# A change to a kernel

A Trainium2 kernel in raw Bass. Each change is traced through the code before it is run; then its result is given, and at the end why.

## The inputs

From the reference program:

~~~python
kernel_name = 'mk_pixart_resid_d2_seqx_r8_7ea5da'
~~~

The reference program's inputs, by name, type and shape:

~~~text
x: float32 [2, 512, 128]
cond_1024: float32 [2, 128]
ctx_1024: float32 [2, 77, 128]
mask_BxS_bf0: bool [2, 512]
mask_BxS2_bf0: bool [2, 77]
L0_xcond_attn1_wq: float32 [128, 1024]
L0_xcond_attn1_wk: float32 [128, 1024]
L0_xcond_attn1_wv: float32 [128, 1024]
L0_xcond_attn1_wo: float32 [1024, 128]
L0_xcond_attn1_bo: float32 [128]
L0_xcond_attn2_wq: float32 [128, 1024]
L0_xcond_attn2_wk: float32 [128, 1024]
L0_xcond_attn2_wv: float32 [128, 1024]
L0_xcond_attn2_wo: float32 [1024, 128]
L0_xcond_attn2_bo: float32 [128]
L0_xcond_ff_w1: float32 [128, 1024]
L0_xcond_ff_b1: float32 [1024]
L0_xcond_ff_w2: float32 [512, 128]
L0_xcond_ff_b2: float32 [128]
L0_xcond_norm1_w: float32 [128, 256]
L0_xcond_norm1_b: float32 [256]
L0_xcond_norm2_w: float32 [128, 256]
L0_xcond_norm2_b: float32 [256]
L0_xcond_norm3_w: float32 [128, 256]
L0_xcond_norm3_b: float32 [256]
L0_ffn_positions: int32 [128]
L0_ffn_theta: float32 [32]
L0_ffn_gamma1: float32 [128]
L0_ffn_gamma2: float32 [128]
L0_ffn_q_w: float32 [128, 1024]
L0_ffn_q_b: float32 [1024]
L0_ffn_k_w: float32 [128, 1024]
L0_ffn_k_b: float32 [1024]
L0_ffn_v_w: float32 [128, 1024]
L0_ffn_v_b: float32 [1024]
L0_ffn_o_w: float32 [1024, 128]
L0_ffn_o_b: float32 [128]
L0_ffn_router_w: float32 [128, 31]
L0_ffn_router_b: float32 [31]
L0_ffn_sh_w1: float32 [128, 128]
L0_ffn_sh_b1: float32 [128]
L0_ffn_sh_w2: float32 [128, 128]
L0_ffn_sh_b2: float32 [128]
L0_ffn_re_w1: float32 [31, 128, 128]
L0_ffn_re_b1: float32 [31, 128]
L0_ffn_re_w2: float32 [31, 128, 128]
L0_ffn_re_b2: float32 [31, 128]
L1_xcond_n1_w: float32 [6, 256, 128]
L1_xcond_n1_b: float32 [6, 256]
L1_xcond_n2_w: float32 [6, 256, 128]
L1_xcond_n2_b: float32 [6, 256]
L1_xcond_n3_w: float32 [6, 256, 128]
L1_xcond_n3_b: float32 [6, 256]
L1_xcond_qkv_w: float32 [6, 384, 128]
L1_xcond_so_w: float32 [6, 128, 128]
L1_xcond_cq_w: float32 [6, 128, 128]
L1_xcond_ck_w: float32 [6, 128, 128]
L1_xcond_cv_w: float32 [6, 128, 128]
L1_xcond_co_w: float32 [6, 128, 128]
L1_xcond_f1_w: float32 [6, 512, 128]
L1_xcond_f1_b: float32 [6, 512]
L1_xcond_f2_w: float32 [6, 128, 512]
L1_xcond_f2_b: float32 [6, 128]
L1_ffn_gate_w: float32 [64, 128]
L1_ffn_gate_bias: float32 [64]
L1_ffn_We_gate: float32 [64, 128, 64]
L1_ffn_We_up: float32 [64, 128, 64]
L1_ffn_We_down: float32 [64, 64, 128]
L1_ffn_Ws_gate: float32 [128, 64]
L1_ffn_Ws_up: float32 [128, 64]
L1_ffn_Ws_down: float32 [64, 128]
~~~

## The kernel

This version passes the check below. Parts that the changes do not touch are left out, as marked.

~~~python
from contextlib import ExitStack
import numpy as np
import concourse.bass as bass
from concourse import mybir
ALU = mybir.AluOpType
ACT = mybir.ActivationFunctionType
AX = mybir.AxisListType
F32 = mybir.dt.float32
BF16 = mybir.dt.bfloat16
I32 = mybir.dt.int32
U8 = mybir.dt.uint8
P = 128
B = 2
S = 512
TB = S // P
T = B * TB
CTX = 77
H = 16
DH = 64
PAIRS = H // 2
LAYERS = 6
HD = 8
# ... lines 23 to 29 stand in the diff
E_R = 31
EW = 2 * P + 1
TOPK_PAD = 40
E_D = 64
F_D = 64
G_D = 8
PAIR_D = E_D // 2
class Chain:
    def __init__(self, eng, sem):
        self.eng, self.sem, self.base, self.n = eng, sem, 0, 0
    def step(self, ins):
        ins.then_inc(self.sem, 1)
        self.n += 1
        return ins
    def after(self, ins):
        self.step(ins)
        self.eng.wait_ge(self.sem, self.base + self.n)
# ... lines 47 to 53 left out
def rstd_steps(c, dve, m, n, rms):
# ... lines 55 to 57 left out
    for _ in range(3):
# ... lines 59 to 73 left out
    for _ in range(3):
# ... lines 75 to 78 left out
def norm_steps(c, dve, m, src, dst, n, rms=False, row=None, apart=None):
    if apart:
        dve.sem_inc(apart, 1)
# ... lines 82 to 84 left out
    if apart:
        dve.sem_inc(apart, 1)
# ... lines 87 to 97 left out
    for bank in banks:
# ... lines 99 to 102 left out
def build(nc, a, debug=None):
    ctx = ExitStack()
    with ctx:
        def sb(name, shape, dt=F32):
            return ctx.enter_context(nc.sbuf_tensor(name, shape, dt))
        taken = []
        def sem(name):
            taken.append(nc.alloc_semaphore(name=name))
            return taken[-1]
# ... lines 112 to 116 left out
        m.sb, m.sem = sb, sem
        m.x = sb("x", [P, T, P])
        m.y = sb("y", [P, T, P])
        m.xn = sb("xn", [P, T, P])
        m.hT = sb("hT", [P, B, S])
        m.st = sb("st", [P, T, 6])
        m.mv = sb("mv", [P, T, 2])
        m.lnv = sb("lnv", [P, T])
        m.lnt = sb("lnt", [P, T])
        m.lnu = sb("lnu", [P, T])
        m.rs = sb("rs", [P, T])
# ... lines 128 to 135 left out
        m.ps = ctx.enter_context(nc.psum_tensor("ps", [P, 8, 512], F32))
        m.big = sb("big", [P, E_MOE * EW])
        m.pair = sb("pair", [P, 4 * S])
        m.cn = sb("cn", [P, T * P])
# ... lines 140 to 144 left out
        e.gates = m.cn[:, 0:T * E_MOE].rearrange("p (t e) -> p t e", e=E_MOE)
        e.b2 = m.cn[0:E_MOE, T * E_MOE:T * E_MOE + P]
        e.rw, e.rb = sb("rw", [P, E_R]), sb("rb", [P, E_R])
        with nc.sbuf_tensor("B_cos", [P, S], F32) as m.cos, nc.sbuf_tensor("B_sin", [P, S], F32) as m.sin, \
# ... lines 149 to 155 stand in the diff
                return finish(nc, a, m)
            stage_b(nc, a, m, e)
        next_stage()
        if debug == "B":
# ... lines 160 to 163 left out
def finish(nc, a, m):
    stored = m.sem("stored")
    with nc.Block() as block:
        @block.sync
        def _(sp):
            sp.dma_start(a["out"].rearrange("(t p) d -> p t d", p=P), m.x[:]).then_inc(stored, 16)
            sp.wait_ge(stored, 16)
# ... lines 171 to 181 left out
class Opening:
    def __init__(self, m, a, loads):
        self.m, self.a, self.loads = m, a, loads
        self.tables_loaded, self.x_loaded, self.cond_loaded, self.rows_loaded, self.ctx_loaded, self.ident_set, \
            self.ident_made, self.emb_done, self.order, self.aff_ready, self.reduced, self.zeroed, \
            self.masked, self.row_order = \
            (m.sem("start_" + s) for s in ("tables_loaded", "x_loaded", "cond_loaded", "rows_loaded", "ctx_loaded",
                                           "ident_set", "ident_made", "emb_done", "order", "aff_ready", "reduced",
                                           "zeroed", "masked", "row_order"))
        self.angle_chain = Chain(None, self.reduced)
        self.inner = [Norm(m, f"A0n{b}", b, src=m.x, dst=m.y) for b in range(B)]
# ... lines 193 to 197 left out
    def sync(self, sp):
# ... lines 199 to 203 left out
        sp.dma_start(m.theta[:], a["theta"]).then_inc(self.tables_loaded, 16)
# ... lines 205 to 240 left out
    def vector(self, dve):
# ... lines 242 to 253 left out
        dve.sem_inc(self.aff_ready, 1)
# ... lines 255 to 299 left out
def norm_block(nc, m, name, k=None, first=None, add_row=None, rms_row=None, to_y=False,
               first_only=False, loads=None, later=None):
    order = m.sem(name + "_order")
    xn_ready, turned, hT_ready = m.sem(name + "_xn"), m.sem(name + "_turned"), m.sem(name + "_hT")
    emb_done, tables = m.sem(name + "_emb"), m.sem(name + "_tables")
    with nc.Block() as block:
# ... lines 306 to 308 left out
        def _(dve):
            c = Chain(dve, order)
            if first:
                norm_steps(c, dve, m, lambda t: m.x[:, t, :], lambda t: m.y[:, t, :], T)
            row = None if rms_row is None else m.rows[:, rms_row, :]
            source = m.x if first_only else m.y
            norm_steps(c, dve, m, lambda t: source[:, t, :], lambda t: m.xn[:, t, :], T, rms_row is not None, row)
            dve.sem_inc(xn_ready, 1)
            if later is not None:
                dve.wait_ge(emb_done, 1)
                set_affine(c, dve, m, m.normb, 3, 18)
            if to_y:
                c.after(dve.tensor_copy(m.y[:], m.xn[:]))
            if add_row is not None:
                c.after(dve.tensor_tensor(m.y[:], m.y[:],
                                          m.rows[:, add_row:add_row + 1, :].broadcast_to([P, T, P]), ALU.add))
        @block.tensor
        def _(pe):
            if later is not None:
                embed(pe, m, later, 18, emb_done)
            pe.wait_ge(xn_ready, 1)
            for b in range(B):
                for t in range(TB):
                    last = pe.transpose(m.ps[:, b, t * P:(t + 1) * P], m.xn[:, b * TB + t, :], m.ident[:])
                last.then_inc(turned, 1)
        @block.scalar
        def _(act):
            if later is not None:
                act.activation(m.sin[:], m.sin[:], ACT.Sin).then_inc(tables, 1)
                act.activation(m.cos[:], m.cos[:], ACT.Sin).then_inc(tables, 1)
                act.wait_ge(tables, 2)
                act.activation(m.sin[:], m.sin[:], ACT.Copy, scale=m.theta[:, 1:2]).then_inc(tables, 1)
                act.activation(m.cosq, m.cos[:], ACT.Copy, scale=0.125).then_inc(tables, 1)
                act.wait_ge(tables, 4)
                act.activation(m.sinq, m.sin[:], ACT.Copy, scale=0.125).then_inc(tables, 1)
            for b in range(B):
                act.wait_ge(turned, b + 1)
                if k is None:
                    act.activation(m.hT[:, b, :], m.ps[:, b, :], ACT.Copy).then_inc(hT_ready, 1)
                else:
                    act.activation(m.hT[:, b, :], m.ps[:, b, :], ACT.Identity, bias=m.aff[:, k, 1, b:b + 1],
                                   scale=m.aff[:, k, 0, b:b + 1]).then_inc(hT_ready, 1)
class Norm:
    def __init__(self, m, name, b, k=None, rms_row=None, add_row=None, src=None, dst=None):
        self.m, self.b, self.k, self.rms_row, self.add_row = m, b, k, rms_row, add_row
        self.src, self.dst = m.y if src is None else src, m.xn if dst is None else dst
        self.order, self.xn_ready, self.turned, self.hT_ready = \
            (m.sem(f"{name}_{s}") for s in ("order", "xn_ready", "turned", "hT_ready"))
# ... lines 357 to 366 left out
    def root(self, dve, part):
        m, c = self.m, self.c
        if part == 0:
            seed_steps(c, dve, m, TB, self.rms_row is not None)
# ... lines 371 to 375 left out
    def apply(self, dve):
        m, b, c = self.m, self.b, self.c
        for t in range(TB):
            k = b * TB + t
            if self.rms_row is not None:
                ins = dve.scalar_tensor_tensor(self.dst[:, k, :], self.src[:, k, :], m.rs[:, t:t + 1], m.rows[:, self.rms_row, :],
                                               ALU.mult, ALU.mult)
            else:
                ins = dve.tensor_scalar(self.dst[:, k, :], self.src[:, k, :], m.mv[:, t, 0:1], m.rs[:, t:t + 1],
                                        ALU.subtract, ALU.mult)
            c.after(ins) if t == TB - 1 else c.step(ins)
        dve.sem_inc(self.xn_ready, 1)
        if self.add_row is not None:
# ... lines 389 to 396 left out
    def copy(self, act, source):
        m, b, k = self.m, self.b, self.k
        if k is None:
            return act.activation(m.hT[:, b, :], source, ACT.Copy)
        return act.activation(m.hT[:, b, :], source, ACT.Identity, bias=m.aff[:, k, 1, b:b + 1],
                              scale=m.aff[:, k, 0, b:b + 1])
# ... lines 403 to 409 stand in the diff
    ring = Mem()
# ... lines 411 to 417 stand in the diff
    S_BANK, PV_BANK, RING = 0, 6, (4, 5, 7)
    keys = lambda t: (t + 1) * P if causal else S
# ... lines 420 to 428 stand in the diff
            return [(("p", i, 0), (0, 1))]
        return [(("p", i, 0), (0,)), (("p", i, 1), (1,))]
    def arrived(eng, key):
        bank, use = place[key]
        eng.wait_ge(filled[bank], use)
        return bank
    def drained(eng, key):
        bank, use = place[key]
        eng.wait_ge(emptied[bank], use)
    ring.arrived, ring.drained = arrived, drained
    with nc.sbuf_tensor(name + "_q", [P, 3, S], F32) as qT, \
            nc.sbuf_tensor(name + "_k", [P, 3, S], F32) as kT, \
            nc.sbuf_tensor(name + "_rot", [P, 2, 2, S], F32) as rot, \
            nc.sbuf_tensor(name + "_v", [P, 4, TB, P], F32) as v, \
            nc.sbuf_tensor(name + "_nm", [P, 2, 2], F32) as nm, \
            nc.sbuf_tensor(name + "_sums", [P, 2, 2], F32) as sums, \
            nc.sbuf_tensor(name + "_inv", [P, 2, 2], F32) as inv, \
            nc.sbuf_tensor(name + "_p", [P, 2, 2, S], F32) as prob, \
            nc.sbuf_tensor(name + "_pT", [P, 2, TB, 2, S], F32) as probT, \
            nc.sbuf_tensor(name + "_cT", [P, 2, S], F32) as cT, nc.Block() as block:
        if opening is not None:
            opening.memory(rot[:].rearrange("p i r s -> p (i r s)"))
            block.sync(opening.sync)
        if opening is not None or rope is not None:
            @block.gpsimd
            def _(pool):
                if opening is not None:
                    opening.gpsimd(pool)
                    opening.masks(pool)
# ... lines 458 to 468 stand in the diff
            weight = lambda n, col: w[:, n % PAIRS, col:col + P]
            uses, turns, begun = dict.fromkeys(RING, 0), [], []
            def fill(key):
                bank = RING[len(turns) % len(RING)]
# ... lines 473 to 479 left out
            def project(n, what):
                if n not in begun:
                    begun.append(n)
                    for (first, _), loaded in zip(W_PARTS, w_loaded):
                        if first == n:
                            pe.wait_ge(loaded, 16)
                    if n == PAIRS and opening is not None:
                        drained(pe, "turn_norm")
                bank = fill((what, n))
                if what == "v":
                    for t in range(TB):
                        last = pe.matmul(ps[:, bank, t * P:(t + 1) * P], lhsT=hT(n)[:, t * P:(t + 1) * P],
                                         rhs=weight(n, WV), start=True, stop=True)
                else:
                    last = pe.matmul(ps[:, bank, :], lhsT=weight(n, column[what]), rhs=hT(n), start=True, stop=True)
                last.then_inc(filled[bank], 1)
            def scores(i):
                n, t = divmod(i, TB)
                if t == 0:
                    if rope is None:
                        drained(pe, ("q", n))
                        drained(pe, ("k", n))
                    else:
                        pe.wait_ge(q_ready, n + 1)
                        pe.wait_ge(k_ready, n + 1)
# ... lines 505 to 507 left out
                for h in range(2):
                    last = pe.matmul(ps[:, first + h, 0:keys(t)], lhsT=qT[half(h), n % 3, t * P:(t + 1) * P],
                                     rhs=kT[half(h), n % 3, 0:keys(t)], start=True, stop=not causal)
                if causal:
# ... lines 512 to 514 left out
                last.then_inc(s_done, 1)
            def turn(i):
                n, t = divmod(i, TB)
                pe.wait_ge(p_ready, 2 * (i + 1))
                for key, heads in turned(i):
                    bank = fill(key)
                    for j, h in enumerate(heads):
# ... lines 522 to 526 left out
            def weigh(n, kt):
                if kt == 0:
                    drained(pe, ("v", n))
                    for t in (TB - 2, TB - 1):
                        for key, _ in turned(n * TB + t):
# ... lines 532 to 535 left out
                for h in range(2):
                    last = pe.matmul(ps[half(h), PV_BANK, q0:S], lhsT=v[:, n % 4, kt, half(h)],
                                     rhs=probT[:, n % 2, kt, h, q0:S], start=kt == 0, stop=kt == TB - 1)
                last.then_inc(pv_done, 1)
            def project_out(n):
                pe.wait_ge(cT_ready, n + 1)
                bank = fill(("out", n))
                for t in range(TB):
                    last = pe.matmul(ps[:, bank, t * P:(t + 1) * P], lhsT=cT[:, n % 2, t * P:(t + 1) * P],
                                     rhs=weight(n, WO), start=True, stop=True)
# ... lines 546 to 557 stand in the diff
                if i + 2 < STEPS:
                    scores(i + 2)
# ... lines 560 to 568 stand in the diff
                    bank = fill("turn_norm")
                    opening.outer[1].turn(pe, ps[:, bank, :]).then_inc(filled[bank], 1)
                if tail is not None:
                    tail.tensor(pe, n, t, ring)
            project_out(N - 2)
            for kt in range(TB):
                weigh(N - 1, kt)
            project_out(N - 1)
        @block.scalar
        def _(act):
            def copy_v(n):
                bank = arrived(act, ("v", n))
                if n >= 4:
# ... lines 582 to 587 stand in the diff
                if i >= 2:
                    for key, _ in turned(i - 2):
                        arrived(act, key)
                for h in range(2):
                    act.activation(prob[:, i % 2, h, 0:keys(t)], ps[:, S_BANK + 2 * (i % 2) + h, 0:keys(t)], ACT.Exp,
                                   bias=nm[:, i % 2, h:h + 1], accum_out=sums[:, i % 2, h:h + 1]).then_inc(exp_done, 1)
            def copy_turned(i):
                n, t = divmod(i, TB)
# ... lines 596 to 603 left out
            def copy_context(n):
# ... lines 605 to 607 left out
                if rope is None:
                    ins = act.activation(cT[:, n % 2, :], ps[:, PV_BANK, :], ACT.Copy)
                else:
                    ins = act.activation(cT[:, n % 2, :], ps[:, PV_BANK, :], ACT.Identity,
                                         bias=bias[:, n % PAIRS, BIAS_V:BIAS_V + 1])
# ... lines 613 to 626 stand in the diff
                if i + 2 < STEPS:
                    exps(i + 2)
                if opening is not None and (n, t) == (PAIRS - 4, 3):
                    bank = arrived(act, "turn_norm")
                    opening.outer[1].copy(act, ps[:, bank, :]).then_inc(emptied[bank], 1)
                if tail is not None:
                    tail.scalar(act, n, t, ring)
            copy_context(N - 2)
            copy_context(N - 1)
        @block.vector
        def _(dve):
            c = Chain(dve, inverted)
            if opening is not None:
                opening.vector(dve)
            def copy_qk(n, i):
                bank = arrived(dve, ("qk"[i], n))
                if n >= 3:
                    dve.wait_ge(s_done, (n - 2) * TB)
                if i == 0:
                    ins = dve.tensor_scalar(qT[:, n % 3, :], ps[:, bank, :], SCALE, None, ALU.mult)
# ... lines 647 to 665 stand in the diff
                dve.wait_ge(s_done, i + 1)
                dve.tensor_reduce(nm[:, i % 2, :], ps[:, first:first + 2, 0:keys(t)], AX.X, ALU.max, negate=True)\
                    .then_inc(max_done, 1)
            def weights(i):
                n, t = divmod(i, TB)
# ... lines 671 to 675 left out
            def add_out(n):
                bank = arrived(dve, ("out", n))
                if n % PAIRS:
                    drained(dve, ("out", n - 1))
                b = n // PAIRS
# ... lines 681 to 698 stand in the diff
                    weights(i + 1)
                if t == 0 and n >= 3:
                    add_out(n - 3)
                    if n - 3 == PAIRS - 1 and tail is not None:
                        drained(dve, ("out", PAIRS - 1))
                if opening is not None:
# ... lines 705 to 707 left out
                if tail is not None:
                    tail.vector(dve, n, t, ring)
            for n in range(N - 3, N):
                add_out(n)
def cross_attention_block(nc, m, name, w, w_loaded, out, head, tail):
    sem = lambda s: m.sem(f"{name}_{s}")
    ones_zeroed, consts_set = sem("ones_zeroed"), sem("consts_set")
    kp_done, vp_done, k_ready, v_ready = sem("kp_done"), sem("vp_done"), sem("k_ready"), sem("v_ready")
    q_done, q_ready, s_done, max_done, split_order = \
        (sem(s) for s in ("q_done", "q_ready", "s_done", "max_done", "split_order"))
    nm_ready, nm_turned, nmT_ready = sem("nm_ready"), sem("nm_turned"), sem("nmT_ready")
    st_done, exp_done, den_done, pv_done, inverted, cn_ready = \
        (sem(s) for s in ("st_done", "exp_done", "den_done", "pv_done", "inverted", "cn_ready"))
    out_done, oT_ready, o_turned, y_added = sem("out_done"), sem("oT_ready"), sem("o_turned"), sem("y_added")
    TAIL_ADDED = 1
    WQ, WK, WV, WO = (P * i for i in range(4))
    N = B * PAIRS
    SCALE = 0.125
    S_BANK, ST_BANK, PV_BANK, DEN_BANK, OUT_BANK, MISC = 0, 2, 4, 5, 6, 7
    CONSTS = 4
    half = lambda h: slice(DH * h, DH * (h + 1))
    ps = m.ps
    with nc.sbuf_tensor(name + "_q", [P, 3, S], F32) as qT, \
            nc.sbuf_tensor(name + "_k", [P, PAIRS, B, CTX], F32) as kT, \
            nc.sbuf_tensor(name + "_v", [CTX, B, PAIRS, P], F32) as v, \
            nc.sbuf_tensor(name + "_nm", [P, 2, 2, TB], F32) as nm, \
            nc.sbuf_tensor(name + "_nmp", [P, TB, P], BF16) as nmp, \
            nc.sbuf_tensor(name + "_nmT", [P, 2, S], BF16) as nmT, \
            nc.sbuf_tensor(name + "_ones2", [P, CTX], BF16) as ones2, \
            nc.sbuf_tensor(name + "_ones", [P, DH], F32) as ones, \
            nc.sbuf_tensor(name + "_p", [CTX, 2, 2, S], F32) as prob, \
            nc.sbuf_tensor(name + "_den", [P, S], F32) as den, \
            nc.sbuf_tensor(name + "_cn", [P, 2, S], F32) as cn, \
            nc.sbuf_tensor(name + "_oT", [P, S], F32) as oT, nc.Block() as block:
        @block.gpsimd
        def _(pool):
            pool.memset(ones2[:], 0.0).then_inc(ones_zeroed, 1)
            pool.memset(nmp[:], 0.0).then_inc(consts_set, 1)
            pool.memset(ones[:], 1.0).then_inc(consts_set, 1)
            pool.wait_ge(ones_zeroed, 1)
            pool.wait_ge(consts_set, 2)
            for h in range(2):
                pool.memset(ones2[DH * h:DH * h + 2, :], 1.0).then_inc(consts_set, 1)
                pool.wait_ge(consts_set, 3 + h)
        @block.tensor
        def _(pe):
            weight = lambda n, col: w[:, n % PAIRS, col:col + P]
            def queries(n):
                if n == 0:
                    pe.wait_ge(v_ready, 2 * B)
                elif n == 1:
                    pe.wait_ge(q_ready, 1)
# ... lines 760 to 763 left out
            def scores(n):
                b, p = divmod(n, PAIRS)
                pe.wait_ge(q_ready, n + 1)
# ... lines 767 to 773 left out
                last.then_inc(s_done, 1)
            def turn_max(n):
                pe.wait_ge(nm_ready, n + 1)
                pe.wait_ge(q_ready, min(n + 2, N))
# ... lines 778 to 822 left out
            for p in range(PAIRS):
                if p in (2, 4, 6):
                    pe.wait_ge(k_ready, p // 2)
# ... lines 826 to 829 left out
            for b in range(B):
                for q in range(2):
                    pe.matmul(ps[0:CTX, 4 + 2 * b + q, :], lhsT=m.ctxT[:, b, :],
                              rhs=w[:, 4 * q:4 * q + 4, WV:WV + P], start=True, stop=True).then_inc(vp_done, 1)
# ... lines 834 to 836 left out
            pe.wait_ge(k_ready, PAIRS // 2)
# ... lines 838 to 856 left out
            pe.wait_ge(max_done, N)
# ... lines 858 to 862 left out
        def _(act):
            def copy_q(n):
                act.wait_ge(q_done, n + 1)
                act.activation(qT[:, n % 3, :], ps[:, MISC, :], ACT.Copy).then_inc(q_ready, 1)
            def copy_max(n):
                act.wait_ge(nm_turned, n + 1)
                act.activation(nmT[:, n % 2, :], ps[:, MISC, 0:S // 2].bitcast(BF16), ACT.Copy).then_inc(nmT_ready, 1)
            def exps(n):
                act.wait_ge(st_done, n + 1)
                if n >= 2:
                    act.wait_ge(pv_done, n - 1)
                act.activation(prob[:, n % 2, :, :], ps[0:CTX, ST_BANK:ST_BANK + 2, :], ACT.Exp, scale=SCALE)\
                    .then_inc(exp_done, 1)
            def copy_out(b):
                act.wait_ge(out_done, (b + 1) * PAIRS)
                act.activation((oT, out)[b][:], ps[:, OUT_BANK, :], ACT.Copy).then_inc(oT_ready, 1)
            for b in range(B):
                for q in range(2):
                    act.wait_ge(vp_done, 2 * b + q + 1)
                    act.activation(v[:, b, 4 * q:4 * q + 4, :],
                                   ps[0:CTX, 4 + 2 * b + q, :].rearrange("p (k d) -> p k d", d=P), ACT.Copy)\
                        .then_inc(v_ready, 1)
            copy_q(0)
            copy_q(1)
            copy_max(0)
            for u in range(N):
                if u + 2 < N:
                    copy_q(u + 2)
                exps(u)
                if u + 1 < N:
                    copy_max(u + 1)
                if u == 2:
                    act.wait_ge(head.turned, 1)
                    head.copy(act, ps[:, OUT_BANK, :]).then_inc(head.hT_ready, 1)
                if u == PAIRS + 1:
                    copy_out(0)
            act.wait_ge(tail.turned, 1)
            tail.copy(act, ps[:, S_BANK, :]).then_inc(tail.hT_ready, 1)
            copy_out(1)
        @block.vector
        def _(dve):
            c = Chain(dve, split_order)
            def row_max(n):
                dve.wait_ge(s_done, n + 1)
# ... lines 907 to 931 left out
            for i in range(PAIRS // 2):
                dve.wait_ge(kp_done, i + 1)
                dve.tensor_copy(kT[:, 2 * i:2 * i + 2, :, :], ps[:, i % 2, 0:2 * B * CTX]
                                .rearrange("p (k b c) -> p k b c", k=2, b=B)).then_inc(k_ready, 1)
# ... lines 936 to 966 left out
def stage_a(nc, a, m):
    w1_loaded = [m.sem(f"A1_w_loaded{i}") for i in range(3)]
    w2_loaded = [m.sem(f"A2_w_loaded{i}") for i in range(3)]
    later_loaded = m.sem("later_loaded")
    C4 = 4
    sem = lambda s: m.sem("A3_" + s)
    loaded, g_done, a_done, gelu_done, u_ready, f_done, y_added = \
        (sem(s) for s in ("loaded", "g_done", "a_done", "gelu_done", "u_ready", "f_done", "y_added"))
    norm2 = [Norm(m, f"A2n{b}", b, k=1, add_row=R_BO2) for b in range(B)]
    norm3 = [Norm(m, f"A3n{b}", b, k=2, add_row=R_FB2) for b in range(B)]
    with nc.sbuf_tensor("A_out", [P, S], F32) as out, nc.sbuf_tensor("A3_w1", [P, 8 * P], F32) as w1, nc.sbuf_tensor("A3_b1", [P, 8], F32) as b1, \
            nc.sbuf_tensor("A3_w2", [P, C4, P], F32) as w2:
        with nc.sbuf_tensor("A1_w", [P, PAIRS, 4 * P], F32) as w_self, \
                nc.sbuf_tensor("A2_w", [P, PAIRS, 4 * P], F32) as w_cross:
            def loads(sp):
# ... lines 982 to 987 left out
                sp.dma_start(m.bias[:], a["B_bias"]).then_inc(later_loaded, 16)
# ... lines 989 to 1014 left out
def feed_forward_a(nc, m, w1, b1, w2, loaded, g_done, a_done, gelu_done, u_ready, f_done, y_added, later_loaded,
                   out, head):
    C4 = 4
    o_turned, out_added = m.sem("A3_o_turned"), m.sem("A3_out_added")
    with nc.sbuf_tensor("A3_g", [P, 2, S], F32) as g, nc.sbuf_tensor("A3_u", [P, B, C4, S], F32) as u, \
            nc.Block() as block:
        @block.sync
        def _(sp):
            sp.wait_ge(later_loaded, 32)
        @block.tensor
        def _(pe):
            for t in range(TB):
                last = pe.transpose(m.ps[:, 6, t * P:(t + 1) * P], out[:, t * P:(t + 1) * P], m.ident[:])
            last.then_inc(o_turned, 1)
            pe.wait_ge(loaded, 48)
            for b in range(B):
                if b:
                    pe.wait_ge(head.hT_ready, 1)
                for i in range(C4):
                    n = b * C4 + i
                    if n >= 2:
                        pe.wait_ge(gelu_done, n - 1)
                    pe.matmul(m.ps[:, n % 2, :], lhsT=w1[:, (C4 + i) * P:(C4 + i + 1) * P], rhs=m.hT[:, b, :],
                              start=True, stop=True).then_inc(g_done, 1)
                    if n >= 2:
                        pe.wait_ge(u_ready, n - 1)
                    pe.matmul(m.ps[:, 2 + n % 2, :], lhsT=w1[:, i * P:(i + 1) * P], rhs=m.hT[:, b, :],
                              start=True, stop=True).then_inc(a_done, 1)
                if b == 0:
                    head.turn(pe, m.ps[:, 7, :]).then_inc(head.turned, 1)
                for t in range(TB):
                    for i in range(C4):
                        if t == 0:
                            pe.wait_ge(u_ready, b * C4 + i + 1)
                        last = pe.matmul(m.ps[:, 4 + b, t * P:(t + 1) * P], lhsT=u[:, b, i, t * P:(t + 1) * P],
                                         rhs=w2[:, i, :], start=i == 0, stop=i == C4 - 1)
                last.then_inc(f_done, 1)
        @block.scalar
        def _(act):
            act.wait_ge(loaded, 48)
            for n in range(B * C4):
                act.wait_ge(g_done, n + 1)
                if n >= 2:
                    act.wait_ge(u_ready, n - 1)
                act.activation(g[:, n % 2, :], m.ps[:, n % 2, :], ACT.Gelu,
                               bias=b1[:, C4 + n % C4:C4 + n % C4 + 1]).then_inc(gelu_done, 1)
                if n == C4 - 1:
                    act.wait_ge(head.turned, 1)
                    head.copy(act, m.ps[:, 7, :]).then_inc(head.hT_ready, 1)
        @block.vector
        def _(dve):
            dve.wait_ge(o_turned, 1)
            y = m.y[:, TB:2 * TB, :]
            dve.tensor_tensor(y, y, m.ps[:, 6, :].rearrange("p (t d) -> p t d", t=TB), ALU.add).then_inc(out_added, 1)
            dve.wait_ge(out_added, 1)
            head.begin(dve)
            head.stats(dve)
            dve.wait_ge(loaded, 48)
            for b in range(B):
                for i in range(C4):
                    n = b * C4 + i
                    dve.wait_ge(gelu_done, n + 1)
                    dve.wait_ge(a_done, n + 1)
                    dve.scalar_tensor_tensor(u[:, b, i, :], m.ps[:, 2 + n % 2, :], b1[:, i:i + 1], g[:, n % 2, :],
                                             ALU.add, ALU.mult).then_inc(u_ready, 1)
                    if n < 2:
                        head.root(dve, 2 * n)
                        head.root(dve, 2 * n + 1)
                    if n == 2:
                        head.apply(dve)
            c = Chain(dve, y_added)
            for b in range(B):
                dve.wait_ge(f_done, b + 1)
                y, x = m.y[:, b * TB:(b + 1) * TB, :], m.x[:, b * TB:(b + 1) * TB, :]
                c.after(dve.tensor_tensor(y, y, m.ps[:, 4 + b, :].rearrange("p (t d) -> p t d", t=TB), ALU.add))
                c.after(dve.tensor_tensor(x, x, y, ALU.add))
B_CHUNK = 4
def stage_b(nc, a, m, e):
    w_loaded = m.sem("B_w_loaded")
    wa_loaded = [m.sem(f"B1_w_loaded{i}") for i in range(3)]
    def loads(sp):
        load_pairs(sp, wa, a["B_w"], wa_loaded)
        for i in range(E_MOE // B_CHUNK):
            part = slice(i * B_CHUNK, (i + 1) * B_CHUNK)
            sp.dma_start(e.w[:, part, :], a["B_ew"][part].rearrange("e p c -> p e c")).then_inc(w_loaded, 16)
# ... lines 1100 to 1106 stand in the diff
        tail = batch0_tail(m, e, Router(m, "B3", e, small, 0), w_loaded)
        self_attention_block(nc, m, "B1", wa, wa_loaded, rope=((m.cosq, m.sinq), (m.cos[:], m.sin[:])), bias=m.bias, tail=tail)
EXPERT_LOADS = E_MOE // B_CHUNK + 3
ROUTER_SMALL = TB * (E_R + 1 + 2 * TOPK_PAD + 8 + 1)
class Router(Norm):
    def __init__(self, m, name, e, small, b):
        super().__init__(m, name, b, rms_row=R_G2)
        self.e = e
        self.logits_done, self.l_ready, self.e_done, self.gates_ready, self.g_turned, self.gT_ready = \
            (m.sem(f"{name}_{s}") for s in ("logits_done", "l_ready", "e_done", "gates_ready", "g_turned", "gT_ready"))
# ... lines 1117 to 1163 left out
def batch0_tail(m, e, r, w_loaded):
    tail = Mem()
    ps = m.ps
# ... lines 1167 to 1184 left out
    def vector(dve, u, kt, ring):
# ... lines 1186 to 1193 left out
        if (u, kt) == (PAIRS + 5, 2):
# ... lines 1195 to 1197 left out
            dve.sem_inc(ring.emptied[bank], 1)
# ... lines 1199 to 1450 left out
        for half in range(2):
# ... lines 1452 to 1530 left out
def stage_c(nc, a, m, e_b):
    with ExitStack() as held:
# ... lines 1533 to 1539 left out
        cross.validc, cross.bias = sb("validc", [CTX, B]), sb("biasx", [CTX, B])
# ... lines 1541 to 1549 left out
        rot = first[:, 0:4 * S].rearrange("p (i k s) -> p i k s", i=2, k=2)
# ... lines 1551 to 1583 left out
        ps = m.ps
        SCALE = 1.0 / float(np.sqrt(np.float32(HD)))
        S_BANK, ST_BANK, PV_BANK, RING = 0, 2, 4, (5, 6, 7)
        (const_loaded, consts_made, consts_set, rows_ready, rows_stacked, w_loaded0, w_loaded1, filled0, filled1,
# ... lines 1588 to 1592 left out
         bias_added, seeded, cross_loaded, kc_ready, sel_made) = \
            (m.sem("C_" + n) for n in
# ... lines 1595 to 1602 left out
        (d_small, d_w_loaded0, d_w_loaded1, dn_ready, d_order, w_ready, gT_ready, sel_set, dsel_made, gate_done, up_done,
         wb_done, silu_done, mid_done, h_ready, down_done, acc_ready) = \
            (m.sem("D_" + n) for n in
# ... lines 1606 to 1608 left out
        y_added = m.sem("C_y_added")
# ... lines 1610 to 1615 left out
        emptied = {0: emptied0, 1: emptied1, 2: emptied2, 3: emptied3, 4: emptied4, 5: emptied5, 6: emptied6, 7: emptied7}
        place = {}
        def arrived(eng, key):
            bank, use = place[key]
            eng.wait_ge(filled[bank], use)
            return bank
        def drained(eng, key):
            bank, use = place[key]
            eng.wait_ge(emptied[bank], use)
# ... lines 1625 to 1635 left out
        with nc.Block() as block:
            @block.tensor
            def _(pe):
                uses, turns = dict.fromkeys(filled, 0), []
                def take(key, bank):
                    uses[bank] += 1
                    place[key] = bank, uses[bank]
                    if uses[bank] > 1:
                        pe.wait_ge(emptied[bank], uses[bank] - 1)
                    return bank
# ... lines 1646 to 1726 left out
                def project(key, n, norm, col):
                    drained(pe, norm)
                    bank = fill(key)
                    pe.matmul(ps[:, bank, :], lhsT=weight(n, col), rhs=hT[:], start=True, stop=True)\
                        .then_inc(filled[bank], 1)
# ... lines 1732 to 1887 left out
                def enter(b, e):
# ... lines 1889 to 1908 left out
                    if e:
# ... lines 1910 to 1915 left out
                        half, pair = divmod(e - 1, PAIR_D // 2)
# ... lines 1917 to 1988 left out
            def _(sp):
# ... lines 1990 to 1997 left out
                def stack(n, i, part):
                    dst = (qs, ks)[i]
                    for r, combo in enumerate(COMBOS):
                        if combo[i] == part:
                            sp.dma_start(dst[r:P:8, n % B, :, :], parts[:, i, part, :]).then_inc(stacked, 16)
# ... lines 2003 to 2068 left out
            def _(pool):
# ... lines 2070 to 2075 left out
                def step(n, s):
                    b, at = n % B, GPSIMD[n % B]
                    if s in at["ADD_K"]:
                        for r in range(2):
                            drained(pool, ("k", n, r))
                        pool.tensor_tensor(full[:, 1, :], rot[:, 1, 0, :], rot[:, 1, 1, :], ALU.add).then_inc(k_sum, 1)
# ... lines 2082 to 2110 left out
                def spread_gates():
# ... lines 2112 to 2114 left out
                    for part in range(3):
                        for half in range(2):
# ... lines 2117 to 2120 left out
                            pool.wait_ge(dsel_made, 2 * part + half + 1)
# ... lines 2122 to 2128 left out
            def _(act):
# ... lines 2130 to 2159 left out
                def step(n, s):
# ... lines 2161 to 2205 left out
                    for q in hits(at["EXP_X"], s):
# ... lines 2207 to 2210 left out
                        for r in range(4):
                            bank = arrived(act, ("stx", n, q, r))
                            act.activation(probx[:, q % 2, r, :], ps[0:CTX, bank, :], ACT.Exp,
                                           bias=cross.bias[:, b:b + 1], scale=SCALE).then_inc(emptied[bank], 1)
# ... lines 2215 to 2221 left out
                    for i in hits(at["GELU"], s):
                        bank = arrived(act, ("ff", n, i))
                        act.activation(u[:, i, :], ps[:, bank, :], ACT.Gelu,
                                       bias=w[:, layer(n) % 2, LB1 + i:LB1 + i + 1]).then_inc(emptied[bank], 1)
# ... lines 2226 to 2233 left out
                def expert(k):
# ... lines 2235 to 2237 left out
                    act.activation(e_b.h[:, k % 2, :], ps[:, bank, :], ACT.Gelu,
                                   bias=e_b.w[:, k % E_MOE, 2 * P:2 * P + 1]).then_inc(emptied[bank], 1)
# ... lines 2240 to 2275 left out
            def _(dve):
# ... lines 2277 to 2328 left out
                def step(n, s):
# ... lines 2330 to 2348 left out
                    if s in at["ADD_Q"]:
                        for r in range(2):
                            drained(dve, ("q", n, r))
                        dve.tensor_tensor(full[:, 0, :], rot[:, 0, 0, :], rot[:, 0, 1, :], ALU.add).then_inc(q_sum, 1)
# ... lines 2353 to 2525 left out
                def consts(i):
                    if i == 0:
# ... lines 2528 to 2532 left out
                        dve.sem_inc(rows_ready, 1)
# ... lines 2534 to 2537 left out
                    else:
# ... lines 2539 to 2545 left out
                        if i == CONST_PARTS - 1:
                            dve.sem_inc(consts_made, CONSTS_MADE)
                def apart(name, b, e):
# ... lines 2549 to 2558 left out
                    elif name == "shift_b":
                        bank = arrived(dve, ("logits_b", b))
                        rt.shift(dve, ps[:, bank, :])
                        dve.sem_inc(emptied[bank], 1)
# ... lines 2563 to 2582 left out
                    elif name == "norm":
# ... lines 2584 to 2588 left out
                        dve.sem_inc(dn_ready, 1)
# ... lines 2590 to 2595 left out
                    elif name == "step":
# ... lines 2597 to 2602 left out
                        if e == 0:
# ... lines 2604 to 2606 left out
                            dve.sem_inc(h_ready, 1)
# ... lines 2608 to 2623 left out
                for late, what in merged(VECTOR, early_plan["DVE"] + plan["DVE"]):
                    if late:
                        apart(*what)
                    else:
                        step(*what)
                for b in range(B):
                    drained(dve, ("da", b))
def kernel(**inputs):
# ... lines 2632 to 2641 left out
    return r.results[0]["out"].reshape(B, S, P)
def lay_out(i):
    cat, stack = np.concatenate, np.stack
    out = {"x": i["x"].reshape(B * S, P), "condT": i["cond_1024"].T,
           "ctxT": i["ctx_1024"].transpose(2, 0, 1)}
    a, c = "L0_xcond_", "L1_xcond_"
    nw = [i[f"{a}norm{k}_w"] for k in (1, 2, 3)] + [i[f"{c}n{k}_w"][l].T for l in range(LAYERS) for k in (1, 2, 3)]
    nb = [i[f"{a}norm{k}_b"] for k in (1, 2, 3)] + [i[f"{c}n{k}_b"][l] for l in range(LAYERS) for k in (1, 2, 3)]
    out["norm_w"] = cat(nw, 1)
    out["norm_b"] = stack(nb).reshape(21, 2, P).transpose(2, 0, 1)
    f = "L0_ffn_"
    out["rows"] = cat([stack([i[a + "attn1_bo"], i[a + "attn2_bo"], i[a + "ff_b2"], i[f + "o_b"],
                              i[f + "gamma1"], i[f + "gamma2"]]), i[c + "f2_b"]])
    def pairs(o, *projections):
        cols = lambda x: x.reshape(P, PAIRS, P)
        first = [cols(x) for x in projections]
        return cat(first[:3] + [o.reshape(PAIRS, P, P).transpose(1, 0, 2)] + first[3:], 2)
    for n, s in (("A1_w", "attn1_"), ("A2_w", "attn2_")):
        q, k, v, o = (i[a + s + x] for x in ("wq", "wk", "wv", "wo"))
        out[n] = pairs(o, q, k, v)
# ... lines 2662 to 2678 stand in the diff
    w2 = cat([i[f + "re_w2"], i[f + "sh_w2"][None]])
    b1 = cat([i[f + "re_b1"], i[f + "sh_b1"][None]])
    out["B_ew"] = cat([w1, w2, b1[:, :, None]], 2)
    out["B_b2"] = cat([i[f + "re_b2"], i[f + "sh_b2"][None]])
    row = np.arange(P)
# ... lines 2684 to 2690 left out
    for l in range(LAYERS):
        q, k, v = i[c + "qkv_w"][l].reshape(3, P, P)
        so, cq, ck, cv, co = (i[c + n + "_w"][l] for n in ("so", "cq", "ck", "cv", "co"))
        layers.append(cat([q[place].T, q[turned].T, k[place].T, k[turned].T, v.T, so.T, cq[placex].T, cq[turnedx].T,
                           co.T, i[c + "f1_w"][l].T,
                           i[c + "f2_w"][l].T.reshape(4, P, P).transpose(1, 0, 2).reshape(P, 4 * P),
                           i[c + "f1_b"][l].reshape(4, P).T], 1))
        cross.append(cat([ck[placex].T, ck[turnedx].T, cv.T], 1))
    out["C_w"] = stack(layers)
    out["C_wx"] = stack(cross, 1)
    out["C_slot"] = (row[:, None] % 32 // HD == np.arange(4)).astype(np.float32)
    inv = (1.0 / np.float32(10000.0) ** (np.arange(HD // 2, dtype=np.float32) / np.float32(HD // 2)))
    angle = np.arange(S, dtype=np.float32)[:, None] * inv.astype(np.float32)
    for name, d in (("", dim), ("x", dimx)):
        side = np.where(d < HD // 2, np.float32(-1), np.float32(1))
        out["C_cos" + name] = np.cos(angle).T[d % (HD // 2)]
        out["C_sin" + name] = np.sin(angle).T[d % (HD // 2)] * side[:, None]
    ms, mc = i["mask_BxS_bf0"], i["mask_BxS2_bf0"]
    out["mask_rows"], out["maskc_rows"] = ms, mc
    out["mask_cols"] = ms.reshape(B, TB, P).transpose(2, 0, 1)
    out["maskc_cols"] = mc.T
    d = "L1_ffn_"
    out["D_gw"], out["D_gb"] = i[d + "gate_w"].T, i[d + "gate_bias"]
    side_by_side = lambda w: w.reshape(PAIR_D, 2, P, F_D).transpose(0, 2, 1, 3).reshape(PAIR_D, P, P)
    out["D_ew"] = stack([side_by_side(i[d + "We_gate"]), side_by_side(i[d + "We_up"]),
                         i[d + "We_down"].reshape(PAIR_D, P, P)], 2)
    wide = lambda w: cat([w, w], 1)
    down = i[d + "Ws_down"]
    out["D_ws"] = stack([wide(i[d + "Ws_gate"]), wide(i[d + "Ws_up"]), cat([down, down], 0)], 1)
    return {n: np.ascontiguousarray(x) for n, x in out.items()}
~~~

## The check

Each version is built for the chip and then run in the instruction-level simulator with its race detector on. The run must end, and the outputs must be finite and agree with the reference within bounds. A version can fail by a data race, a semaphore race, a deadlock, NaN or inf, wrong values, a read of memory that it has not written, or a refusal by the build. The simulator fills memory that was never written with NaN and refuses most reads of bytes that still belong to an earlier tile.

## Change 1, to the kernel above

~~~diff
--- before.py
+++ after.py
@@ -23,7 +23,7 @@
 EPS = 1e-5
 NEG = -1.0e30
 RSQRT_MAGIC = 0x5F3759DF
-BIAS_V = 4
+BIAS_Q, BIAS_K, BIAS_V = range(3)
 R_BO1, R_BO2, R_FB2, R_OB, R_G1, R_G2, R_F2B = range(7)
 ROWS = 6 + LAYERS
 E_MOE = 32
@@ -149,7 +149,7 @@
                 nc.sbuf_tensor("B_theta", [P, 2], F32) as m.theta, \
                 nc.sbuf_tensor("maskq", [P, P], BF16) as m.maskq, nc.sbuf_tensor("maskk", [P, P], BF16) as m.maskk, \
                 nc.sbuf_tensor("normw_later", [P, 18 * 2 * P], F32) as m.normw_later, \
-                nc.sbuf_tensor("B1_bias", [P, PAIRS, 5], F32) as m.bias:
+                nc.sbuf_tensor("B1_bias", [P, PAIRS, 3], F32) as m.bias:
             stage_a(nc, a, m)
             next_stage()
             if debug == "A":
@@ -403,7 +403,8 @@
 def self_attention_block(nc, m, name, w, w_loaded, rope=None, bias=None, tail=None, opening=None):
     causal = rope is not None
     sem = lambda s: m.sem(f"{name}_{s}")
-    roped, q_ready, k_ready = sem("roped"), sem("q_ready"), sem("k_ready")
+    raw_ready, swapped, cos_done, sin_done, q_ready, k_ready = \
+        (sem(s) for s in ("raw_ready", "swapped", "cos_done", "sin_done", "q_ready", "k_ready"))
     s_done, max_done, exp_done, inverted, p_ready = \
         (sem(s) for s in ("s_done", "max_done", "exp_done", "inverted", "p_ready"))
     pv_done, cT_ready = sem("pv_done"), sem("cT_ready")
@@ -411,7 +412,7 @@
     ring.filled = {bank: sem(f"filled{bank}") for bank in (4, 5, 7)}
     ring.emptied = {bank: sem(f"emptied{bank}") for bank in (4, 5, 7)}
     filled, emptied, place = ring.filled, ring.emptied, {}
-    WQ, WK, WV, WO, WQR, WKR = (P * i for i in range(6))
+    WQ, WK, WV, WO = (P * i for i in range(4))
     N = B * PAIRS
     STEPS = N * TB
     SCALE = 0.125
@@ -420,9 +421,7 @@
     first_q = lambda kt: kt * P if causal else 0
     half = lambda h: slice(DH * h, DH * (h + 1))
     ps = m.ps
-    pieces = ("q", "qr", "k", "kr") if causal else ("q", "k")
-    column = {"q": WQ, "qr": WQR, "k": WK, "kr": WKR}
-    at_step = (("q", "qr"), ("k", "kr"), ("v",), ()) if causal else (("q",), ("k",), ("v",), ())
+    column = {"q": WQ, "k": WK}
     def turned(i):
         n, t = divmod(i, TB)
         if 2 * keys(t) <= S:
@@ -458,11 +457,23 @@
                 if rope is not None:
                     for n in range(N):
                         for i, (dst, ready) in enumerate(((qT, q_ready), (kT, k_ready))):
-                            pool.wait_ge(roped, n * 4 + 2 * i + 2)
-                            if n >= 3:
-                                pool.wait_ge(s_done, (n - 2) * TB)
-                            pool.tensor_tensor(dst[:, n % 3, :], rot[:, i, 0, :], rot[:, i, 1, :], ALU.add)\
+                            turned_rows = rot[:, i, 1, :]
+                            pool.wait_ge(swapped, 32 * (2 * n + i + 1))
+                            pool.tensor_tensor(turned_rows, turned_rows, rope[i][1], ALU.mult).then_inc(sin_done, 1)
+                            pool.wait_ge(sin_done, 2 * n + i + 1)
+                            pool.wait_ge(cos_done, 2 * n + i + 1)
+                            pool.tensor_tensor(dst[:, n % 3, :], dst[:, n % 3, :], turned_rows, ALU.add)\
                                 .then_inc(ready, 1)
+        if rope is not None:
+            @block.sync
+            def _(sp):
+                for n in range(N):
+                    for i, ready in enumerate((q_ready, k_ready)):
+                        sp.wait_ge(raw_ready, 2 * n + i + 1)
+                        if n:
+                            sp.wait_ge(ready, n)
+                        for r in range(2):
+                            sp.dma_start(rot[r:P:2, i, 1, :], rot[1 - r:P:2, i, 0, :]).then_inc(swapped, 16)
         @block.tensor
         def _(pe):
             hT = lambda n: m.hT[:, n // PAIRS, :]
@@ -546,12 +557,12 @@
                 last.then_inc(filled[bank], 1)
             if opening is not None:
                 opening.tensor(pe, ps[:, S_BANK, :])
-            for what in pieces:
+            for what in "qk":
                 project(0, what)
             for i in range(2):
                 scores(i)
                 project(i, "v")
-            for what in pieces:
+            for what in "qk":
                 project(1, what)
             for i in range(STEPS):
                 n, t = divmod(i, TB)
@@ -560,9 +571,8 @@
                 turn(i)
                 if n:
                     weigh(n - 1, t)
-                if n + 2 < N:
-                    for what in at_step[t]:
-                        project(n + 2, what)
+                if n + 2 < N and t < 3:
+                    project(n + 2, "qkv"[t])
                 if t == TB - 1 and n >= 2:
                     project_out(n - 2)
                 if opening is not None and (n, t) == (PAIRS - 4, 3):
@@ -582,6 +592,15 @@
                     act.wait_ge(pv_done, (n - 3) * TB)
                 act.activation(v[:, n % 4, :, :], ps[:, bank, :].rearrange("p (t d) -> p t d", d=P), ACT.Copy)\
                     .then_inc(emptied[bank], 1)
+            def copy_raw(n, i):
+                bank = arrived(act, ("qk"[i], n))
+                if n:
+                    act.wait_ge(swapped, 32 * (2 * n + i - 1))
+                    act.wait_ge(cos_done, 2 * n + i - 1)
+                act.activation(rot[:, i, 0, :], ps[:, bank, :], ACT.Identity,
+                               bias=bias[:, n % PAIRS, BIAS_Q + i:BIAS_Q + i + 1]).then_inc(emptied[bank], 1)
+                drained(act, ("qk"[i], n))
+                act.sem_inc(raw_ready, 1)
             def exps(i):
                 n, t = divmod(i, TB)
                 act.wait_ge(max_done, i + 1)
@@ -613,14 +632,22 @@
                 ins.then_inc(cT_ready, 1)
             if opening is not None:
                 opening.scalar(act, ps[:, S_BANK, :])
+            if rope is not None:
+                copy_raw(0, 0)
+                copy_raw(0, 1)
             exps(0)
             copy_v(0)
             exps(1)
             copy_v(1)
+            if rope is not None:
+                copy_raw(1, 0)
+                copy_raw(1, 1)
             for i in range(STEPS):
                 n, t = divmod(i, TB)
                 if t == 0 and n >= 2:
                     copy_context(n - 2)
+                if rope is not None and t in (1, 2) and n + 2 < N:
+                    copy_raw(n + 2, t - 1)
                 copy_turned(i)
                 if t == 2 and n + 2 < N:
                     copy_v(n + 2)
@@ -647,19 +674,16 @@
                 else:
                     ins = dve.tensor_copy(kT[:, n % 3, :], ps[:, bank, :])
                 ins.then_inc(emptied[bank], 1)
-            def rotate(n, i, r):
-                bank = arrived(dve, (pieces[2 * i + r], n))
-                if n and r == 0:
-                    dve.wait_ge((q_ready, k_ready)[i], n)
-                dve.scalar_tensor_tensor(rot[:, i, r, :], ps[:, bank, :], bias[:, n % PAIRS, 2 * i + r:2 * i + r + 1],
-                                         rope[i][r], ALU.add, ALU.mult).then_inc(emptied[bank], 1)
-                drained(dve, (pieces[2 * i + r], n))
-                dve.sem_inc(roped, 1)
-            def take(n, what):
+            def rotate(n, i):
+                dve.wait_ge(raw_ready, 2 * n + i + 1)
+                if n >= 3:
+                    dve.wait_ge(s_done, (n - 2) * TB)
+                dve.tensor_tensor((qT, kT)[i][:, n % 3, :], rot[:, i, 0, :], rope[i][0], ALU.mult).then_inc(cos_done, 1)
+            def take(n, i):
                 if rope is None:
-                    copy_qk(n, "qk".index(what))
+                    copy_qk(n, i)
                 else:
-                    rotate(n, *divmod(pieces.index(what), 2))
+                    rotate(n, i)
             def row_max(i):
                 n, t = divmod(i, TB)
                 first = S_BANK + 2 * (i % 2)
@@ -681,18 +705,17 @@
                 y = m.y[:, b * TB:(b + 1) * TB, :]
                 dve.tensor_tensor(y, y, ps[:, bank, :].rearrange("p (t d) -> p t d", t=TB), ALU.add)\
                     .then_inc(emptied[bank], 1)
-            for what in pieces:
-                take(0, what)
+            for i in range(2):
+                take(0, i)
             row_max(0)
             row_max(1)
             weights(0)
-            for what in pieces:
-                take(1, what)
+            for i in range(2):
+                take(1, i)
             for i in range(STEPS):
                 n, t = divmod(i, TB)
                 if n + 2 < N and t in (1, 2):
-                    for what in at_step[t - 1]:
-                        take(n + 2, what)
+                    take(n + 2, t - 1)
                 if i + 2 < STEPS:
                     row_max(i + 2)
                 if i + 1 < STEPS:
@@ -1100,7 +1123,7 @@
         sp.dma_start(e.b2, a["B_b2"]).then_inc(w_loaded, 16)
         sp.dma_start(e.rw[:], a["B_rw"]).then_inc(w_loaded, 16)
         sp.dma_start(e.rb[:], a["B_rb"].rearrange("(o e) -> o e", o=1).broadcast_to([P, E_R])).then_inc(w_loaded, 16)
-    with nc.sbuf_tensor("B1_w", [P, PAIRS, 6 * P], F32) as wa, \
+    with nc.sbuf_tensor("B1_w", [P, PAIRS, 4 * P], F32) as wa, \
             nc.sbuf_tensor("B3_small", [P, ROUTER_SMALL], F32) as small:
         norm_block(nc, m, "B0n", first=True, rms_row=R_G1, to_y=True, add_row=R_OB, loads=loads,
                    later=m.normw_later)
@@ -2662,17 +2685,11 @@
     out["A_w1"] = i[a + "ff_w1"]
     out["A_b1"] = i[a + "ff_b1"].reshape(8, P).T
     out["A_w2"] = i[a + "ff_w2"].reshape(4, P, P).transpose(1, 0, 2)
-    even_odd = np.arange(DH).reshape(DH // 2, 2).T.reshape(-1)
-    order = (np.arange(H)[:, None] * DH + even_odd).reshape(-1)
-    swap = (np.arange(H)[:, None] * DH + np.roll(even_odd, DH // 2)).reshape(-1)
     q, k, v, o = (i[f + x] for x in ("q_w", "k_w", "v_w", "o_w"))
-    bq, bk, bv = (i[f + x] for x in ("q_b", "k_b", "v_b"))
-    bias = stack([bq[order], bq[swap], bk[order], bk[swap], bv], 1).reshape(PAIRS, P, 5)
-    out["B_bias"] = bias.transpose(1, 0, 2)
-    out["B_w"] = pairs(o, q[:, order], k[:, order], v, q[:, swap], k[:, swap])
-    half = DH // 2
-    sign = np.tile(np.repeat(np.array([-1.0, 1.0], np.float32), half), 2)
-    out["theta"] = stack([np.tile(i[f + "theta"], 4), sign], 1)
+    out["B_bias"] = stack([i[f + x] for x in ("q_b", "k_b", "v_b")], 1).reshape(PAIRS, P, 3).transpose(1, 0, 2)
+    out["B_w"] = pairs(o, q, k, v)
+    sign = np.tile(np.array([-1.0, 1.0], np.float32), DH)
+    out["theta"] = stack([np.tile(np.repeat(i[f + "theta"], 2), 2), sign], 1)
     out["positions"] = np.arange(S, dtype=np.float32)
     out["B_rw"], out["B_rb"] = i[f + "router_w"], i[f + "router_b"]
     w1 = cat([i[f + "re_w1"], i[f + "sh_w1"][None]])
~~~

### Trace

1. Hunks in order.
   - `BIAS_Q, BIAS_K, BIAS_V = range(3)`, and the bias buffer goes from 5 to 3 columns.
   - `roped` gives way to `raw_ready`, `swapped`, `cos_done`, `sin_done`. `WQR`, `WKR`, `pieces` and `at_step` go.
   - The Pool loop now does a sin product in place on `rot[:, i, 1, :]`, then adds it into `dst`.
   - A new sync queue copies odd and even partitions of `rot[:, i, 0, :]` into `rot[:, i, 1, :]`, incrementing `swapped`.
   - PE projects "qk" up front and `"qkv"[t]` in the loop, through banks 4, 5, 7.
   - ACT gains `copy_raw`, called twice before `exps(0)`, twice after `copy_v(1)`, then at t = 1 and 2.
   - DVE `rotate` becomes one cos product into `qT`/`kT`.
   - `B1_w` shrinks to 4*P columns. The host drops the even/odd permutation and interleaves theta and sign.

2. Values. Does the rotation still match? An even partition p receives raw p+1 through `rot[r:P:2, i, 1, :]` with r = 0 from `rot[1 - r:P:2, i, 0, :]`. Sign is -1 on even and +1 on odd, giving x0·cos − x1·sin and x1·cos + x0·sin. `np.tile(np.repeat(i[f + "theta"], 2), 2)` has 32·2·2 = 128 entries, one angle per pair, two heads. The bias is added by `ACT.Identity` before both products. q and k share the new column order, so their dot product does not change. `BIAS_V` = 2 matches the stack order q, k, v. The arithmetic holds.

3. Operand legality. ACT reads a PSUM bank and writes SBUF fp32 with a [P,1] bias. Pool reads `rot`, `qT` and `rope[i][1]`. `m.sin` is an SBUF tensor; the line that places `m.sinq` is left out, so its memory is not settled here. The DMA steps partitions in dim 0 with step 2 over 64 partitions, and later dims stay inside the row. Buffers only shrink. No refusal shows in printed lines.

4. Is `rot[:, i, 0, :]` reused too early? `copy_raw(n, i)` waits `swapped >= 32 * (2n+i-1)` and `cos_done >= 2n+i-1`. Task (n-1, i) is the (2n+i-1)th in the order q0, k0, q1, k1, so the counts name the right DMA pair and the right DVE read. The DVE half is exact, because one queue increments `cos_done` by one per task. The `swapped` half depends on what its counts mean; step 7 takes that up.

5. `rot[:, i, 1, :]` and `dst`. The sync queue waits `ready >= n`, which Pool raises on the add of (n-1, i), so the old contents have been consumed. Between Pool's product and its add stands `pool.wait_ge(sin_done, 2n+i+1)`. The DVE write of `dst[:, n % 3]` waits `s_done >= (n-2)*TB` from n = 3; at n = 3 that is 4, all scores of n = 0. Pool's add waits `cos_done`. `raw_ready` rises only after `drained(act, ...)` has seen the ACT write complete. These orders hold.

6. Deadlock? PE fills q0 (bank 4) and k0 (5), then `scores(0)` waits `q_ready` 1 and `k_ready` 1. ACT runs both `copy_raw(0, ·)` before `exps(0)`, so sync, DVE and Pool can finish. v0 takes 7, v1 takes 4, q1 takes 5, k1 takes 7 once `copy_v(0)` empties it. ACT reaches `copy_raw(1, ·)` after `exps(1)` and `copy_v(1)`, neither of which needs q1.
   Middle trip, i = 1: PE filled turn0 and q2 at i = 0; ACT empties turn0, then q2, then turn1, the fill order. DVE `take(2, 0)` at i = 1 waits `raw_ready` 5, issued by ACT at that step after `exps(2)`, whose `row_max(2)` DVE issued at i = 0. Last projection: n + 2 = 15 at n = 13, copied on ACT at t = 1 and 2 and on DVE at the same steps. No cycle appears.

7. What does a count on `swapped` prove? Each task issues two DMAs of +16. For n = 0 ACT runs `copy_raw(0, 0)` and `copy_raw(0, 1)` in succession; with `if n:` false, neither waits on `swapped`. Sync then waits `raw_ready` 1, issues the two q DMAs, waits `raw_ready` 2, and issues the two k DMAs. Sync skips `if n:` too and never waits for `swapped`. Four DMAs, total 64, can be in flight on one semaphore.
   Pool then waits `swapped >= 32` and multiplies `rot[:, 0, 1, :]`. That 32 can be made of q's first DMA and k's first DMA, or of partial engine increments from all four. Does the shared sync queue forbid it? The Trainium skill's DMA page says completion is not FIFO per issuing engine, and that two in-flight DMAs sharing one semaphore let a partial-count wait pass before the earlier one has landed; it asks for one semaphore per in-flight slot.

8. Does a later wait rescue it? For (n, 1), sync waits `k_ready >= n`, which follows Pool's (n-1, 1), not the q DMAs of n. `copy_raw(n, 1)` waits `swapped >= 64n`, which does not cover (n, 0) either. At n = 1 the same pair overlaps: the wait for 96 can be met by mixed increments of q1 and k1. In the steady loop t = 1 and t = 2 are an ACT step apart, yet no printed wait ties the k issue to the q DMAs' completion. `copy_raw(n, 0)` waiting 32·(2n-1) likewise sits at a partial total while k's DMAs of n-1 may be open. Only waits at multiples of 64 count a closed set.

9. Consequence. If the early count passes, Pool reads or overwrites `rot[:, 0, 1, :]` while a q DMA is still writing it, so a data race on those bytes stands behind the same fault. Its root is the wait itself, which different increments can satisfy. The passing code's waits on `loaded` at 48 and on `later_loaded` at 32, and its per-part lists `wa_loaded`, do not bear on this pair.

10. Weighing. Values and progress close on printed lines. The open finding is `pool.wait_ge(swapped, 32 * (2 * n + i + 1))`, first met at n = 0, i = 0 with both pairs of DMAs unordered. It does not need an unlucky numeric outcome for a detector that reasons about orderings. The forecast is a semaphore race at the first trip. The remaining doubt is whether the detector treats DMAs of one queue as completing in issue order.

Verdict before the run: it fails with a semaphore race (chance of passing: 33 in 100).

### Result

The version failed with a semaphore race.

~~~text
SemaphoreRace: Pool (I-4481) waits for semaphore $121 B1_swapped >= 32, which can be met by SP (I-4643) (incremented it to 16), SP (I-4644) (incremented it to 32) and also by SP (I-4646) (incremented it to 48), SP (I-4647) (incremented it to 64): on hardware the wait may pass after either.
~~~

## Trying a fix

Steps 7 and 8 found this. I-4643 and I-4644 are q's two DMAs, which Pool's I-4481 should count to 32; I-4646 and I-4647 are k's, reaching 64. The sync queue must finish each pair before issuing the next, which covers Pool's and ACT's waits on `swapped` without another semaphore.

~~~diff
--- before.py
+++ after.py
@@ -471,4 +471,6 @@
                     for i, ready in enumerate((q_ready, k_ready)):
                         sp.wait_ge(raw_ready, 2 * n + i + 1)
+                        if n or i:
+                            sp.wait_ge(swapped, 32 * (2 * n + i))
                         if n:
                             sp.wait_ge(ready, n)
~~~

Each pair's increments now come after all those counted by earlier waits at 32·(2n+i), so no wait on `swapped` can be met by another set. The new wait names only DMAs already issued ahead of it on the same queue, so it closes no cycle. No semaphore or buffer is added. What remains is a second fault hidden behind the first, in the left-out ring or tail lines. Chance of passing: 87 in 100.

The patched version passed the check.

The run confirms that no wait on `swapped` can now be met by another pair's increments; the patched version was not run on a chip. The second fault that the try feared in the left-out lines did not show. The patch cures the fault but adds more order than needed: q's and k's copies, which write different parts of `rot`, can no longer be in flight together. One semaphore for each stream would keep that overlap. The rest of the change stays, and no other printed place needs mending.

## Why change 1 failed

The deciding rule comes from the message and from the Trainium skill's DMA page: DMAs of one queue need not complete in issue order. An increment that a wait did not count is safe when it is ordered after the wait or after the increments that the wait counted. A chip would be harmed: Pool could multiply `rot[:, 0, 1, :]` before q's copy has landed. Before the change no DMA fed these rows; Pool waited on `roped`, which DVE alone raised in order.

The trace in hindsight. The forecast was right, by the right cause. Step 7 decided it.

Step 8 has one false sentence: "Only waits at multiples of 64 count a closed set." By the printed lines 192 is not closed in the failing version. `copy_raw(3, 0)` waits `swapped` >= 160 and `cos_done` >= 5, and runs at i = 5, when ACT has issued exps only up to step 6, all of n below 2. Sync then asks `q_ready` >= 3, so q's copies for n = 3 can be in flight beside k's for n = 2. The patched version closes this total too, because sync first waits for 192 itself.

Step 3 left the placement of `m.sinq` open, as its line is left out. The result settles the doubt of step 10: the detector does not take DMAs of one queue as completing in order.

To carry over. When a change puts several DMAs on one semaphore, even from one queue, check for each wait at a partial total whether a later DMA can already be in flight; queue order does not close the count, so streams that overlap and are waited for separately need their own semaphores, or else the later DMAs have to be ordered after that wait or after the increments that it counts.
